# A change to a kernel

A Trainium2 kernel in raw Bass. Each change is traced through the code before it is run; then its result is given, and at the end why.

## The inputs

From the reference program:

~~~python
kernel_name = 'mk_gnn_preln_d1_gnn_r32_c5feb2'
_drawn_inputs = setup_inputs
def setup_inputs(seed: int=0):
    np.random.seed(seed)
    _w = jnp.asarray
    def _rec_inputs():
        import jax
        import jax.numpy as jnp
        _gk = jax.random.key(seed)
        x = -0.000202 + 1 * jax.random.normal(jax.random.fold_in(_gk, 1), (3125, 128), jnp.float32)
        src = jax.random.randint(jax.random.fold_in(_gk, 2), (50000,), 0, 3125, jnp.int32)
        dst = jax.random.randint(jax.random.fold_in(_gk, 3), (50000,), 0, 3125, jnp.int32)
        _o = jnp.argsort(dst, stable=True)
        src = src[_o]
        dst = dst[_o]
        edge_type_16 = jax.random.randint(jax.random.fold_in(_gk, 12), (50000,), 0, 16, jnp.int32)
        node_type_8 = jax.random.randint(jax.random.fold_in(_gk, 13), (3125,), 0, 8, jnp.int32)
        return (x, src, dst, edge_type_16, node_type_8)
    x, src, dst, edge_type_16, node_type_8 = _rec_inputs()
    def _L0_gnn_setup():
        import jax, jax.numpy as jnp
        import numpy as np
        N_NODES = 50000
        N_EDGES = 20000
        D = 128
        N_RELS = 16
        N_NTYPES = 8
        key = jax.random.key(seed)
        ks = jax.random.split(key, 9)
        return {'feats': jax.random.normal(ks[0], (N_NODES, D), dtype=jnp.float32), 'W_edge': jax.random.normal(ks[1], (N_RELS, D, D), dtype=jnp.float32) / np.sqrt(D), 'b_edge': jax.random.normal(ks[2], (N_RELS, D), dtype=jnp.float32) * 0.02, 'W_node': jax.random.normal(ks[3], (N_NTYPES, D, D), dtype=jnp.float32) / np.sqrt(D), 'b_node': jax.random.normal(ks[4], (N_NTYPES, D), dtype=jnp.float32) * 0.02, 'src': jax.random.randint(ks[5], (N_EDGES,), 0, N_NODES, dtype=jnp.int32), 'dst': jax.random.randint(ks[6], (N_EDGES,), 0, N_NODES, dtype=jnp.int32), 'ntypes': jax.random.randint(ks[7], (N_NODES,), 0, N_NTYPES, dtype=jnp.int32), 'etypes': jax.random.randint(ks[8], (N_EDGES,), 0, N_RELS, dtype=jnp.int32)}
    _L0_gnn_all = _L0_gnn_setup()
    _L0_gnn_in = {k: v for k, v in _L0_gnn_all.items() if k in ('W_edge', 'b_edge', 'W_node', 'b_node')}
    del _L0_gnn_all
    return {'x': x, 'src': src, 'dst': dst, 'edge_type_16': edge_type_16, 'node_type_8': node_type_8, 'L0_gnn_W_edge': _L0_gnn_in['W_edge'], 'L0_gnn_b_edge': _L0_gnn_in['b_edge'], 'L0_gnn_W_node': _L0_gnn_in['W_node'], 'L0_gnn_b_node': _L0_gnn_in['b_node']}
def setup_inputs(seed=0):
    import zlib
    import numpy as np
    out = dict(_drawn_inputs(seed))
    spreads = {}
    factors = {'L0_gnn_b_node': 7.548}
    for name, (base, spread) in spreads.items():
        noise = np.random.default_rng([zlib.crc32(name.encode()), seed]).standard_normal(out[name].shape)
        drawn = base * np.exp(spread * noise) if base else spread * noise
        out[name] = jnp.asarray(drawn.astype(out[name].dtype))
    for name, factor in factors.items():
        out[name] = (out[name] * factor).astype(out[name].dtype)
    return out
~~~

## The kernel

This version passes the check below. Parts that the changes do not touch are left out, as marked.

~~~python
import concourse.bass as bass
from concourse import mybir
from contextlib import ExitStack
F32, F16, I32, BF16 = mybir.dt.float32, mybir.dt.float16, mybir.dt.int32, mybir.dt.bfloat16
ALU = mybir.AluOpType
ACT = mybir.ActivationFunctionType
AX = mybir.AxisListType
def gnn_layer(nc, x, src, dst, etype, ntype, w_edge, b_edge, w_node, b_node, out):
    N, D = x.shape
    E = src.shape[0]
    R = w_edge.shape[0]
    K = w_node.shape[0]
    P = 128
    NB = (N + P - 1) // P
    SEG = 8
    NLAST = N - (NB - 1) * P
# ... lines 17 to 25 left out
    PPB = 8
    LATE = 3
    BODY = 4 * PPB
# ... lines 29 to 35 stand in the diff
    assert MID <= 2048
    FETCH_PARTS = ((0, 9), (9, 17), (17, NB))
    assert 2 * (LATE + ITERS * BODY) <= NTF
    PADTYPE = 64
    PER = BODY + 2
    QUADS = (NT + 3) // 4
    WQ = 44
    CB = 7
    CA = 5
    CITERS = QUADS // (2 * CB)
    assert CITERS * 2 * CB == QUADS and 2 * QUADS == PAIRS and CB * WQ <= 512
    CN = NB * P + WQ
    RCW = NB * R * P // P
    PIECES = 3
# ... lines 50 to 56 stand in the diff
    with ctx:
        def sb(name, shape, dt):
            return ctx.enter_context(nc.sbuf_tensor(name, shape, dt))
        def ps(name, shape, dt=F32):
            return ctx.enter_context(nc.psum_tensor(name, shape, dt))
        def sem(name):
            return ctx.enter_context(nc.semaphore(name))
        xs = sb("xs", [P, NB, D], F32)
        hh = sb("hh", [P, NB, 2 * D], F16)
        union_a = sb("union_a", [P, 2 * R * P], F32)
        hf = union_a[:, 0:NB * D].rearrange("p (b d) -> p b d", d=D)
        Sn = union_a[:, :].rearrange("p (q t n) -> p q t n", q=2, t=R)
        union_b = sb("union_b", [P, 2 * R * P], F32)
        MROWS = 3 * CH + 1
# ... lines 71 to 78 stand in the diff
        stats = sb("stats", [P, NB, 6], F32)
        mv = sb("mv", [P, NB, 2], F32)
        rstd = sb("rstd", [P, NB], F32)
# ... lines 82 to 106 left out
        kcol = sb("kcol", [P, 1], F32)
        wmask = sb("wmask", [P, NB, K], F32)
        w_all = sb("w_all", [P, R + K, D], F32)
        bias = sb("bias", [P, D], F32)
        bsel = sb("bsel", [P, NB * P], F32)
        S = sb("S", [P, R, RING + W], F32)
        G = sb("G", [P, 2 * (BODY + LATE), 2 * D], F16)
# ... lines 114 to 118 left out
        count_of = union_b[:, CN:CN + WQ * 2 * CB].bitcast(F16).rearrange("p (n c) -> p n c", n=WQ)
# ... lines 120 to 125 left out
        dg = sb("dg", [P, 2, K, P], F16)
        hN = sb("hN", [P, 2, K, P], F32)
        viol = hN[:, :, :, :].rearrange("p q k n -> p (q k n)")
        bs = sb("bs", [64, 2, P], F32)
        os_ = sb("os", [P, 2, D], F32)
        nt_row = G[:, :, :].rearrange("p s d -> p (s d)").bitcast(I32)[:, 0:NB * P]
        goh = G[:, 8:8 + R * P // (2 * D), :].rearrange("p s d -> p (s d)")
# ... lines 133 to 141 left out
        node_ps = ps("node_ps", [P, K, P])
        out_ps = ps("out_ps", [P, 512])
        node_flat = node_ps[:, :, :].rearrange("p k n -> p (k n)")
# ... lines 145 to 150 stand in the diff
        ntrow_in = sem("ntrow_in")
        consts = sem("consts")
        vstep = sem("vstep")
        var_ready = sem("var_ready")
        std_ready = sem("std_ready")
        rstd_ready = sem("rstd_ready")
        hi_done = sem("hi_done")
        et_out = sem("et_out")
# ... lines 159 to 167 stand in the diff
        h_ready = sem("h_ready")
        h_stored = sem("h_stored")
        src_ready = sem("src_ready")
# ... lines 171 to 174 left out
        zeroed_s = sem("zeroed_s")
        mask_ready = sem("mask_ready")
        cvec = sem("cvec")
        c_oh = sem("c_oh")
        c_mm = sem("c_mm")
        c_out = sem("c_out")
        c_out_v = sem("c_out_v")
# ... lines 182 to 186 left out
        pair_mm = sem("pair_mm")
        s_add = sem("s_add")
        rc_in = [sem("rc_in0"), sem("rc_in1")]
        scaled = sem("scaled")
# ... lines 191 to 193 left out
        zeroed = sem("zeroed")
        dg_ready = sem("dg_ready")
        node_mm = sem("node_mm")
        hn_ready = sem("hn_ready")
        out_mm = sem("out_mm")
        fin = sem("fin")
        os_free = sem("os_free")
        row_in = [sem("row_in0"), sem("row_in1")]
        row_used = sem("row_used")
        count_set = sem("count_set")
        fetch_oh = sem("fetch_oh")
        fetch_mm = sem("fetch_mm")
        fetched = sem("fetched")
# ... lines 207 to 211 left out
        g_mm = sem("g_mm")
        g_blk = sem("g_blk")
# ... lines 214 to 216 left out
        def sp_load_rc(sp, b, p):
            sp.wait_ge(scaled, b + 1)
# ... lines 219 to 223 left out
        def sp_load_row(sp, f, p):
            sp.wait_ge(row_used, f + 1)
# ... lines 226 to 229 left out
        def dve_fetch(dve, b, p, use, part):
            if part == 0:
                dve.wait_ge(row_in[p], (use + 1) * 16)
                nc.vector.tensor_scalar(src_r16[:, p, :], src_row[:, p, :], float(-MID), None,
                                        ALU.add).then_inc(row_used, 1)
                dve.wait_ge(fetch_mm, b + 1)
                dve.wait_ge(row_used, b + 3)
            first, end = FETCH_PARTS[part]
            nc.vector.tensor_tensor(fetch[:, first:end, :],
                                    src_r16[:, p:p + 1, :].to_broadcast([P, end - first, P]),
                                    node_of[:, first:end, :], ALU.is_equal).then_inc(fetch_oh, 1)
        def pe_fetch(pe, b, part):
            pe.wait_ge(fetch_oh, 3 * b + part + 1)
            if part == 0:
                pe.wait_ge(fetched, b + 1)
            for k in range(*FETCH_PARTS[part]):
                last = nc.tensor.matmul(misc[:, 0:2 * D], fetch[:, k, :], hh[:, k, :],
                                        start=(k == 0), stop=(k == NB - 1))
            if part == 2:
                last.then_inc(fetch_mm, 1)
        def act_fetch(act, b):
            act.wait_ge(fetch_mm, b + 2)
            nc.scalar.activation(G[:, 2 * slot_of(fetch_pair(b)) + 1, :], misc[:, 0:2 * D],
                                 ACT.Copy).then_inc(fetched, 1)
# ... lines 254 to 259 left out
        def sp_store(sp, b, p, use, rows=P):
            sp.wait_ge(fin, b + 3)
            sp.dma_start(out[bass.ds(b * P, rows), :], os_[0:rows, p, :]).then_inc(stored[p], 16)
            sp.wait_ge(stored[p], (use + 1) * 16)
            sp.sem_inc(os_free, 1)
        def act_node(act, b, p):
            act.wait_ge(node_mm, b + 1)
            for k in range(K):
                last = nc.scalar.activation(dg[:, p, k, :], id16[:, :], ACT.Copy,
                                            scale=wmask[:, bass.ds(b, 1), k])
            last.then_inc(dg_ready, 1)
# ... lines 271 to 279 stand in the diff
        def act_zero_quarters(act, b, r):
            act.wait_ge(quart, 4 * (b + 1))
            nc.scalar.activation(S[:, :, r * P:(r + 1) * P], zeros3, ACT.Copy).then_inc(zeroed, 1)
        def pe_node(pe, b, p):
            pe.wait_ge(dg_ready, b + 1)
            pe.wait_ge(hn_ready, b + 1)
            for half in range(2):
                kk = slice(half * K // 2, (half + 1) * K // 2)
                for part in range(2):
                    last = nc.tensor.matmul(node_ps[:, kk, :],
                                            hh[:, bass.ds(b, 1), part * D:(part + 1) * D].rearrange("p o d -> p (o d)"),
                                            dg[:, p, kk, :], start=(part == 0), stop=(part == 1))
            last.then_inc(node_mm, 1)
# ... lines 293 to 298 stand in the diff
                nc.tensor.matmul(into[0:rows, 0:D], hN[:, p, k, 0:rows], w_all[:, R + k, :],
                                 start=(k == 0), stop=False)
            nc.tensor.matmul(into[0:rows, 0:D], bs[0:40, p, 0:rows], bias[0:40, :], start=False, stop=False)
        def pe_out_edge(pe, b, p, half, into=None, rows=P):
            into = out_ps if into is None else into
            if half == 0:
                pe.wait_ge(scaled, b + 3)
            for t in range(half * R // 2, (half + 1) * R // 2):
                last = nc.tensor.matmul(into[0:rows, 0:D], Sn[:, p, t, 0:rows], w_all[:, t, :],
                                        start=False, stop=(t == R - 1))
            if half == 1:
                last.then_inc(out_mm, 1)
        def pe_out_quarters(pe, b, p, half, into=None, rows=P):
            into = out_ps if into is None else into
            pe.wait_ge(quart, 4 * b + 2 * half + 2)
            for t in range(half * R // 2, (half + 1) * R // 2):
                last = nc.tensor.matmul(into[0:rows, 0:D], Sn[:, p, t, 0:rows], w_all[:, t, :],
                                        start=False, stop=(t == R - 1))
# ... lines 317 to 323 stand in the diff
                b, v = k // PPB, k % PPB
                if b >= 1 and v in quarter_steps(b - 1):
                    users.append(("quarter", 4 * (b - 1) + quarter_steps(b - 1).index(v)))
                users.append(("pair", LATE + k))
# ... lines 328 to 332 left out
        place = {user: k for k, user in enumerate(users)}
        def bank_of(user):
            return acc[place[user] % 4]
        def added_upto(pair):
            if pair < LATE:
                return pair + 1
            i, u = (pair - LATE) // BODY, (pair - LATE) % BODY
            return LATE + i * PER + u + 1
        def wait_bank(pe, user):
            k = place[user] - 4
            if k >= 0:
                kind, n = users[k]
                if kind == "pair":
# ... lines 346 to 360 left out
        def dve_scale(dve, b, p, r, use, rows=P):
            dve.wait_ge(rc_in[p], (use + 1) * 16)
            dve.wait_ge(out_mm, b + 1)
            if rows == P:
                dve.wait_ge(zeroed, b + 1)
            nc.vector.tensor_tensor(Sn[:, p, :, 0:rows], S[:, :, r * P:r * P + rows], rcb[:, p, :, 0:rows],
                                    ALU.mult).then_inc(scaled, 1)
        def dve_quarter(dve, b, q, adds, rows=P):
            user = ("quarter", 4 * b + q)
            if q == 0:
                dve.wait_ge(out_mm, b + 1)
                if rows == P:
                    dve.wait_ge(zeroed, b + 1)
# ... lines 374 to 379 left out
        def dve_finish(dve, b, p, result=None, rows=P):
            result = out_ps if result is None else result
            dve.wait_ge(out_mm, b + 3)
            dve.wait_ge(os_free, b + 1)
            nc.vector.scalar_tensor_tensor(os_[0:rows, p, :], result[0:rows, 0:D], 0.0,
                                           xs[0:rows, bass.ds(b, 1), :].rearrange("p o d -> p (o d)"),
                                           ALU.max, ALU.add).then_inc(fin, 1)
# ... lines 387 to 403 left out
        def gather(pool, slot, index, done):
            nc.gpsimd.indirect_dma_start(
                out=G[:, slot, :], out_offset=None, in_=h_table[:, :],
                in_offset=bass.IndirectOffsetOnAxis(ap=index, axis=0)).then_inc(done, 16)
        block = ctx.enter_context(nc.Block())
        @block.sync
        def _(sp):
# ... lines 411 to 416 left out
            sp.dma_start(xs[0:NLAST, NB - 1, :], x[(NB - 1) * P:N, :]).then_inc(x_in[4], 16)
            for k, c in enumerate((4, 0, 1, 2, 3)):
                sp.wait_ge(h_ready, k + 1)
                sp.dma_start(h_table[5 * c * P:5 * (c + 1) * P, :].rearrange("(b p) d -> p b d", p=P),
                             hh[:, 5 * c:5 * (c + 1), :]).then_inc(h_stored, 16)
            sp.dma_start(w_all[:, 0:R, :], w_edge.rearrange("t d f -> d t f")).then_inc(w_in, 16)
            sp.dma_start(w_all[:, R:R + K, :], w_node.rearrange("t d f -> d t f")).then_inc(w_in, 16)
            sp.wait_ge(consts, 2)
            sp.dma_start(bias[0:R, :], b_edge[:, :]).then_inc(w_in, 16)
            sp.dma_start(bias[32:32 + K, :], b_node[:, :]).then_inc(w_in, 16)
            sp.wait_ge(flag_ready, 1)
            bad = sp.value_load(flag[0:1, 0:1], min_val=0, max_val=FLAG_MAX)
# ... lines 429 to 442 stand in the diff
                for b in range(NB - 1):
                    if 2 <= b + 1 < NB - 2:
# ... lines 445 to 451 left out
            with sp.Else():
                def one(b, p, use, rows=P):
                    sp.wait_ge(g_rc, b + 1)
                    sp.dma_start(rc_table[bass.ds(b, 1)].rearrange("o t n -> (o t) n"),
# ... lines 456 to 466 left out
        def _(pool):
# ... lines 468 to 483 left out
            nc.gpsimd.iota(kcol[32:64, :], pattern=[[0, 1]], base=0, channel_multiplier=1,
                           allow_small_or_imprecise_dtypes=True).then_inc(consts, 1)
            pool.wait_ge(consts, 6)
# ... lines 487 to 493 stand in the diff
                for a in range(2):
                    gather(pool, 2 * slot_of(j) + a, src_t[:, 2 * j + a:2 * j + a + 1],
# ... lines 496 to 498 left out
            with pool.If(bad < 1):
                for pair in range(LATE, PAIRS):
                    if pair >= SLOTS:
                        pool.wait_ge(pair_mm, BODY + pair - SLOTS + 1)
                        pool.sem_inc(issuing, 1)
                    for a in range(2):
                        if not is_fetched(pair, a):
                            n = gathers_upto(pair, a)
                            gather(pool, 2 * slot_of(pair) + a, src_t[:, 2 * pair + a:2 * pair + a + 1], landed[n % TURN])
            with pool.Else():
                pool.wait_ge(mask_ready, 1)
                for s in range(0, NB, SEG):
                    with pool.Fori(0, min(SEG, NB - s) * NT) as n:
                        pool.wait_ge(g_src, s * NT + n + 1)
# ... lines 513 to 519 stand in the diff
            nc.scalar.activation(vv[:, 1, :], vv[:, 1, :], ACT.Sqrt)
            row = 0
            for arr in (src, dst, etype):
                act.dma_start(meta_i[:, row:row + CH - 1, :],
                              arr[0:(CH - 1) * P * P].rearrange("(c p e) -> p c e", p=P, e=P)
                              ).then_inc(meta_in, 16)
                full = NTF - (CH - 1) * P
                act.dma_start(meta_i[0:full, row + CH - 1, :],
                              arr[(CH - 1) * P * P:NTF * P].rearrange("(p e) -> p e", e=P)
                              ).then_inc(meta_in, 16)
                act.dma_start(meta_i[full:full + 1, row + CH - 1, 0:ELAST],
                              arr[NTF * P:E].rearrange("(o e) -> o e", o=1)).then_inc(meta_in, 16)
                row += CH
            act.dma_start(meta_i[0:NB - 1, row, :],
                          ntype[0:(NB - 1) * P].rearrange("(p e) -> p e", e=P)).then_inc(meta_in, 16)
            act.dma_start(meta_i[NB - 1:NB, row, 0:NLAST],
                          ntype[(NB - 1) * P:N].rearrange("(o e) -> o e", o=1)).then_inc(meta_in, 16)
# ... lines 537 to 543 stand in the diff
                last.then_inc(relu_done, 1)
            def high(c):
                act.wait_ge(relu_done, c + 1)
                nc.scalar.activation(hh[:, 5 * c:5 * c + 5, 0:D], hf[:, 5 * c:5 * c + 5, :],
                                     ACT.Copy).then_inc(hi_done, 1)
# ... lines 549 to 558 stand in the diff
            relu(3)
            high(2)
            high(3)
            nc.scalar.activation(src_t[:, :], acc[0][:, 0:TC], ACT.Copy).then_inc(src_ready, 1)
            act.wait_ge(meta_tr, 4)
# ... lines 564 to 571 stand in the diff
            nc.scalar.activation(count_of, iota_w[:, 0:WQ].unsqueeze(2).to_broadcast([P, WQ, 4 * CB]),
                                 ACT.Copy).then_inc(count_set, 1)
            for buf in cnt_q:
                nc.scalar.activation(buf, zcol[0:R, :].to_broadcast([R, CN]), ACT.Copy).then_inc(cnt_zeroed, 1)
# ... lines 576 to 578 left out
            with act.If(bad < 1):
                act.wait_ge(seg_ready, 1)
                act.wait_ge(cnt_zeroed, 2)
                for i in range(CITERS):
                    for q in range(2):
                        batch = 2 * i + q
                        at = windows(quad_i, batch * CB, CA, mybir.EngineType.Activation)
                        act.wait_ge(c_mm, batch + 2)
                        for v in range(CA):
                            last = nc.scalar.activation(cnt_q[(q + v) % 2][:, bass.ds(at[v], WQ)],
# ... lines 589 to 603 stand in the diff
                body(0, True)
# ... lines 605 to 612 stand in the diff
                        act.wait_ge(g_mm, n + 1)
                        nc.scalar.activation(src_s[:, 0:1], src_t[:, bass.ds(t, 1)],
                                             ACT.Copy).then_inc(g_src, 1)
                def one(b, p):
                    sweep(b)
# ... lines 618 to 623 stand in the diff
                    one(2 * i + 1, 1)
# ... lines 625 to 630 stand in the diff
                for c in range(CH):
                    last = nc.tensor.transpose(acc[a][:, c * P:(c + 1) * P], meta_f[:, a * CH + c, :], id32[:, :])
                last.then_inc(meta_tr, 1)
            nc.tensor.transpose(misc[:, 0:P], meta_f[:, 3 * CH, :], id32[:, :]).then_inc(meta_tr, 1)
# ... lines 635 to 637 left out
            pe.wait_ge(viol_ready, 1)
            pe.wait_ge(et_out, 3)
            nc.tensor.matmul(misc[0:1, 256:257], ones[:, 0:1], nviol[:, 1:2],
# ... lines 641 to 652 stand in the diff
                def count(batch):
                    q = batch % 2
                    pe.wait_ge(c_oh, batch + 1)
                    if batch >= 2:
                        pe.wait_ge(c_out, batch)
                        pe.wait_ge(c_out_v, batch)
# ... lines 659 to 664 left out
                    last.then_inc(c_mm, 1)
                def sums(pair, o):
# ... lines 667 to 673 left out
                    for a, w in ((1, W), (0, W0)):
                        for part in range(2):
                            last = nc.tensor.matmul(window[:, :, 0:w],
                                                    G[:, 2 * g_slot + a, part * D:(part + 1) * D],
                                                    oh[:, o, a, 0:R * w].rearrange("p (t n) -> p t n", n=w),
                                                    start=(a == 1 and part == 0), stop=(a == 0 and part == 1))
                    last.then_inc(pair_mm, 1)
                for j in range(LATE):
# ... lines 682 to 685 left out
                def body(i, first):
                    for u in range(BODY):
                        g, v = u // PPB, u % PPB
                        before = not (first and g == 0)
                        if v == PPB - 1 and before:
                            pe.wait_ge(fetched, 4 * i + g + 1)
# ... lines 692 to 694 left out
                        if first and LATE + u == CITERS:
                            pe.wait_ge(c_out, 2 * CITERS + 1)
                            pe.wait_ge(c_out_v, 2 * CITERS + 1)
# ... lines 698 to 725 left out
            with pe.Else():
                pe.wait_ge(w_in, 64)
                def tile(s, n, first, last_tile):
                    pe.wait_ge(g_rows[s // SEG], (n - s * NT + 1) * 16)
                    pe.wait_ge(g_oh, n + 1)
                    for q in range(4):
                        for part in range(2):
                            nc.tensor.matmul(acc[q][:, :], G[:, 0, part * D:(part + 1) * D],
                                             goh[:, q * 512:(q + 1) * 512],
                                             start=first and part == 0, stop=last_tile and part == 1)
                    nc.tensor.matmul(misc[0:R, 0:P], gt[:, :], gn[:, :],
                                     start=first, stop=last_tile).then_inc(g_mm, 1)
                def one(s, b, p):
                    pe.wait_ge(g_blk, b + 1)
# ... lines 740 to 751 left out
        def _(dve):
            steps = [0]
            def own(ins):
                ins.then_inc(vstep, 1)
                steps[0] += 1
            def settle():
                dve.wait_ge(vstep, steps[0])
            nc.vector.memset(xs[:, NB - 1, :], 0.0)
            nc.vector.memset(vv[:, 1, :], 1.0)
# ... lines 761 to 767 stand in the diff
                    own(nc.vector.bn_stats(stats[:, b, :], xs[:, b, :]))
                settle()
                for b in range(5 * c, 5 * c + 5):
                    own(nc.vector.bn_aggr(mv[:, b, :], stats[:, b, :]))
            def variance(part):
                settle()
                nc.vector.tensor_scalar(vv[:, 0, PARTS[part]], mv[:, PARTS[part], 1], 1e-5, None,
                                        ALU.add).then_inc(var_ready, 1)
            def inverse(part):
                bb = PARTS[part]
                var, r, t = (vv[:, k, bb] for k in range(3))
                dve.wait_ge(var_ready, part + 1)
                dve.wait_ge(std_ready, part + 1)
                own(nc.vector.reciprocal(r, t))
                settle()
                own(nc.vector.scalar_tensor_tensor(t, r, -0.5 * H_SCALE, r, ALU.mult, ALU.mult))
                settle()
                own(nc.vector.tensor_tensor(t, t, var, ALU.mult))
                settle()
                own(nc.vector.scalar_tensor_tensor(rstd[:, bb], t, 1.5 * H_SCALE, r, ALU.add, ALU.mult))
                settle()
                nc.vector.scalar_tensor_tensor(nmr[:, bb], mv[:, bb, 0], -1.0, rstd[:, bb],
                                               ALU.mult, ALU.mult).then_inc(rstd_ready, 1)
            def split(c):
# ... lines 792 to 814 stand in the diff
            settle()
            own(nc.vector.tensor_scalar(hh[:, 20:25, 0:D], hf[:, 20:25, :], 0.0, None, ALU.max))
            settle()
            nc.vector.scalar_tensor_tensor(hh[:, 20:25, D:2 * D], hf[:, 20:25, :], 0.0, hh[:, 20:25, 0:D],
# ... lines 819 to 824 left out
            own(nc.vector.tensor_tensor(rel[:, :].rearrange("p (j a) -> p j a", a=2),
                                        dst_t[:, :].rearrange("p (j a) -> p j a", a=2),
                                        base_b[:, :].unsqueeze(2).to_broadcast([P, TC // 2, 2]), ALU.subtract))
            own(nc.vector.tensor_tensor(relq[:, :].rearrange("p (j a) -> p j a", a=4),
# ... lines 829 to 836 left out
            own(nc.vector.tensor_tensor(viol[:, V2:V3], base_b[:, 0:PAIRS], pair16[:, :], ALU.subtract))
            own(nc.vector.tensor_copy(quad_f[:, :], base_b[:, 0:2 * QUADS:2]))
            settle()
            own(nc.vector.tensor_tensor(viol[:, V3:V4], quad_f[:, 2:QUADS], quad_f[:, 0:QUADS - 2],
                                        ALU.subtract))
            settle()
            def in_range(cols, values, low, high):
                own(nc.vector.tensor_scalar(viol[:, cols], values, -0.5 * (low + high), 2.0 / (high - low + 1),
                                            ALU.add, ALU.mult))
            in_range(slice(0, V1 // 2), rel[:, 0:V1:2], 0, W0 - 1)
            in_range(slice(V1 // 2, V1), rel[:, 1:V1:2], 0, W - 1)
            in_range(slice(V1, V2), relq[:, :], 0, WQ - 1)
            in_range(slice(V2, V3), viol[:, V2:V3], -16 * LATE, AHEAD)
            in_range(slice(V3, V4), viol[:, V3:V4], WQ, 2 * N)
            settle()
            own(nc.vector.tensor_reduce(nviol[:, 0:1], viol[:, 0:V4], AX.X, ALU.max, apply_absolute_value=True))
            settle()
# ... lines 854 to 856 left out
            own(nc.vector.tensor_copy(base_i[:, :], dst_t[0:1, 0:TC:2]))
            own(nc.vector.tensor_copy(quad_i[:, :], dst_t[0:1, 0:4 * QUADS:4]))
            settle()
            own(nc.vector.tensor_scalar(ring_i[:, :], base_i[:, :], RING - 1, None, ALU.bitwise_and))
            dve.wait_ge(et_out, 3)
            own(nc.vector.scalar_tensor_tensor(seg[:, 0:TC:2], et_t[:, 0:TC:2], float(W0), rel[:, 0:TC:2],
                                               ALU.mult, ALU.add))
            settle()
            nc.vector.scalar_tensor_tensor(seg[:, 1:TC:2], et_t[:, 1:TC:2], float(W), rel[:, 1:TC:2],
# ... lines 866 to 881 stand in the diff
                nc.vector.tensor_scalar(ind, count, 1.0, None, ALU.min).then_inc(cvec, 1)
                nc.vector.tensor_scalar(rc, count, 1.0, H_SCALE, ALU.max, ALU.mult).then_inc(cvec, 1)
                dve.wait_ge(cvec, steps_before + 2)
                nc.vector.reciprocal(rc, rc).then_inc(done, 1)
            with dve.If(bad < 1):
                DVE = mybir.EngineType.DVE
                def count_oh(batch, q):
                    c0 = batch * 4 * CB
                    for one_hots, column, n in ((tcnt, et16, R), (ncnt, relq, WQ)):
                        last = nc.vector.tensor_tensor(
                            one_hots[:, q, :, :],
                            column[:, bass.ds(c0, 4 * CB)].unsqueeze(1).to_broadcast([P, n, 4 * CB]),
                            count_of[:, 0:n, :], ALU.is_equal)
                    last.then_inc(c_oh, 1)
                def count_out(batch, at):
                    q = batch % 2
                    for v in range(CA, CB):
                        last = nc.vector.tensor_copy(cnt_q[(q + v) % 2][:, bass.ds(at[v - CA], WQ)],
                                                     count_v[q][:, v * WQ:(v + 1) * WQ])
                    last.then_inc(c_out_v, 1)
                def count_step(batch):
                    at = windows(quad_i, batch * CB + CA, CB - CA, DVE)
                    dve.wait_ge(c_mm, batch + 2)
                    if batch + 2 < 2 * CITERS:
# ... lines 906 to 911 left out
                def onehot(o, cols):
                    for a, width in ((0, R * W0), (1, R * W)):
                        last = nc.vector.tensor_scalar(oh[:, o, a, 0:width], iota_w[:, 0:width], cols[:, a:a + 1],
                                                       None, ALU.is_equal)
                    last.then_inc(oh_ready, 1)
                def add(pair, at, adds):
                    dve.wait_ge(pair_mm, BODY + pair + 1)
                    dve.wait_ge(s_add, adds)
                    span = S[:, :, bass.ds(at, W)]
                    nc.vector.tensor_tensor(span, span,
                                            bank_of(("pair", pair))[:, 0:R * W].rearrange("p (t n) -> p t n", n=W),
                                            ALU.add).then_inc(s_add, 1)
# ... lines 924 to 927 left out
                at = windows(ring_i, 0, LATE, DVE)
                for j in range(LATE):
                    ahead = j + LATE
                    count_step(2 * j)
                    count_step(2 * j + 1)
# ... lines 933 to 957 stand in the diff
                    done = 0
                    for u in range(BODY):
                        pair = LATE + i * BODY + u
                        g, v = u // PPB, u % PPB
                        if u % 4 == 0:
                            at = windows(ring_i, LATE + i * BODY + u, 4, DVE)
                        ahead = pair + 3
# ... lines 965 to 975 stand in the diff
                            dve_quarter(dve, b - 1, quarter_steps(b - 1).index(v), n0 + done)
                        onehot((u + 3) % 4, seg[:, 2 * ahead:2 * ahead + 2])
# ... lines 978 to 981 left out
                        add(pair, at[u % 4], n0 + done)
                        done += 1
                        if u == BODY - 1:
                            dve.wait_ge(zeroed, 4 * i + g + 1)
                            dve.wait_ge(s_add, n0 + done)
                            nc.vector.tensor_tensor(S[:, :, 0:W], S[:, :, 0:W], S[:, :, RING:RING + W],
                                                    ALU.add).then_inc(s_add, 1)
# ... lines 989 to 1001 left out
                for q in range(4):
                    dve_quarter(dve, NB - 2, q, LATE + ITERS * PER)
                add(PAIRS - 1, at[0], LATE + ITERS * PER)
                for q in range(4):
                    dve_quarter(dve, NB - 1, q, LATE + ITERS * PER + 1, NLAST)
# ... lines 1007 to 1012 stand in the diff
                    n = b * NT + t
                    v0 = 1 + b + n * GV
                    def done(k):
                        dve.wait_ge(g_vec, v0 + k)
                    dve.wait_ge(g_mm, n + 1)
                    done(0)
                    d, v, lo, hi, col = (gcol[:, k:k + 1] for k in range(5))
                    nc.vector.tensor_tensor(v, dst_t[:, bass.ds(t, 1)], bbase[:, 0:1],
# ... lines 1021 to 1024 left out
                    nc.vector.scalar_tensor_tensor(col, et_t[:, bass.ds(t, 1)], float(P), v,
                                                   ALU.mult, ALU.add).then_inc(g_vec, 1)
                    done(4)
                    nc.vector.scalar_tensor_tensor(d, col, 1.0, lo, ALU.add, ALU.mult).then_inc(g_vec, 1)
# ... lines 1029 to 1031 left out
                    nc.vector.tensor_scalar(goh[:, :], iota1[:, :], d, None, ALU.is_equal)
                    nc.vector.tensor_scalar(gn[:, :], iota_w[:, 0:P], v, None, ALU.is_equal)
                    nc.vector.tensor_scalar(gt[:, :], iota_w[:, 0:R], et_t[:, bass.ds(t, 1)], None,
                                            ALU.is_equal).then_inc(g_oh, 1)
                def one(b, p, use):
                    with dve.Fori(0, NT) as t:
                        tile(b, t)
                    dve.wait_ge(g_mm, (b + 1) * NT + 1)
                    dve.wait_ge(zeroed, b + 1)
# ... lines 1041 to 1046 left out
                    nc.vector.tensor_scalar(bbase[:, 0:1], bbase[:, 0:1], float(P), None,
                                            ALU.add).then_inc(g_vec, 1)
                    dve.sem_inc(g_blk, 1)
# ... lines 1050 to 1073 left out
~~~

## The check

Each version is built for the chip and then run in the instruction-level simulator with its race detector on. The run must end, and the outputs must be finite and agree with the reference within bounds. A version can fail by a data race, a semaphore race, a deadlock, NaN or inf, wrong values, a read of memory that it has not written, or a refusal by the build. The simulator fills memory that was never written with NaN and refuses most reads of bytes that still belong to an earlier tile. The race detector takes semaphore waits and drains, with what follows from them, as order. Queue order serves between TensorE's matmuls and transposes, except in the row-tile case below; on another engine it does not order a compute instruction's write after an earlier compute instruction's read, whatever the distance. It also counts as data races, when nothing orders them, two engines on one PSUM bank and 32-partition quadrant, reads included; two matmuls from different row tiles of one tiling mode into one bank and quadrant; and two Pool instructions in which different Q7 cores both read or both write the same 16 partitions, the cores being counted from each operand's start partition. A wait on an engine's compute instruction covers its earlier compute instructions. Most reads of SBUF or PSUM bytes last written under another tensor's name are refused, padding included.

## Change 1, to the kernel above

~~~diff
--- before.py
+++ after.py
@@ -29,7 +29,7 @@
     ITERS = (PAIRS - LATE) // BODY
     assert PAIRS - LATE - ITERS * BODY == 1 and NB == 4 * ITERS + 1 and R * W <= 512
     AHEAD = 128
-    SLOTS = 12
+    SLOTS = 16
     TURN = 2 * SLOTS
     H_SCALE = 4096.0
     MID = NB * P // 2
@@ -50,7 +50,8 @@
     BLK = R * P
     QT = R // 4
     h_table = nc.dram_tensor("h_table", (NB * P, 2 * D), F16, kind="Internal").ap()
-    cnt_table = nc.dram_tensor("cnt_table", (NB, R, P), F32, kind="Internal").ap()
+    cnt_tables = [nc.dram_tensor(f"cnt_table{q}", (NB, R, P), F32, kind="Internal").ap() for q in range(2)]
+    ind_table = nc.dram_tensor("ind_table", (NB, R, P), F32, kind="Internal").ap()
     rc_table = nc.dram_tensor("rc_table", (NB, R, P), F32, kind="Internal").ap()
     piece_table = nc.dram_tensor("piece_table", (PIECES, NB * BLK), BF16, kind="Internal").ap()
     ctx = ExitStack()
@@ -71,8 +72,8 @@
         meta_i = union_b[:, 0:MROWS * P].bitcast(I32).rearrange("p (c e) -> p c e", e=P)
         meta_f = union_b[:, MROWS * P:2 * MROWS * P].rearrange("p (c e) -> p c e", e=P)
         cnt_q = [union_b[0:R, 0:CN], union_a[0:R, 0:CN]]
-        cnt = cnt_q[0]
         rc_w = union_a[:, CN:CN + RCW]
+        rc_w2 = union_a[:, CN + RCW:CN + 2 * RCW]
         rcb = union_b[:, :].rearrange("p (q t n) -> p q t n", q=2, t=R)
         pieces = union_b[0:PIECES, :].bitcast(BF16).rearrange("p (h c) -> p h c", h=2)
         rc_p = sb("rc_p", [P, PIECES, RCW], BF16)
@@ -145,6 +146,8 @@
         count_a = [misc[0:R, :], node_flat[0:R, 0:512]]
         count_v = [out_ps[0:R, :], node_flat[0:R, 512:1024]]
         xpad_set = sem("xpad_set")
+        row_padded = sem("row_padded")
+        rows_masked = sem("rows_masked")
         x_in = [sem(f"x_in{c}") for c in range(5)]
         meta_in = sem("meta_in")
         w_in = sem("w_in")
@@ -159,9 +162,13 @@
         relu_done = sem("relu_done")
         meta_cast = sem("meta_cast")
         cnt_zeroed = sem("cnt_zeroed")
-        cnt_ready = sem("cnt_ready")
         cnt_moved = sem("cnt_moved")
+        cnt_back = sem("cnt_back")
         ind_ready = sem("ind_ready")
+        ind_moved = sem("ind_moved")
+        ind_in = sem("ind_in")
+        hi_pool = sem("hi_pool")
+        bs_ready = sem("bs_ready")
         meta_tr = sem("meta_tr")
         dst_out = sem("dst_out")
         base_bc = sem("base_bc")
@@ -271,9 +278,10 @@
         def act_node_out(act, b, p):
             act.wait_ge(node_mm, b + 3)
             act.wait_ge(out_mm, b + 1)
-            nc.scalar.activation(bs[0:40, p, :], bsel[0:40, bass.ds(b * P, P)], ACT.Copy)
             nc.scalar.activation(hN[:, p, :, :], node_ps[:, :, :], ACT.Copy,
                                  scale=1.0 / H_SCALE).then_inc(hn_ready, 1)
+        def act_bias(act, b, p):
+            nc.scalar.activation(bs[0:40, p, :], bsel[0:40, bass.ds(b * P, P)], ACT.Copy).then_inc(bs_ready, 1)
         def act_zero(act, b, r):
             act.wait_ge(scaled, b + 3)
             nc.scalar.activation(S[:, :, r * P:(r + 1) * P], zeros3, ACT.Copy).then_inc(zeroed, 1)
@@ -293,6 +301,7 @@
         def pe_out_node(pe, b, p, into=None, rows=P):
             into = out_ps if into is None else into
             pe.wait_ge(hn_ready, b + 2)
+            pe.wait_ge(bs_ready, b + 1)
             if into is out_ps:
                 pe.wait_ge(fin, b + 2)
             for k in range(K):
@@ -317,7 +326,7 @@
             if half == 1:
                 last.then_inc(out_mm, 1)
         def quarter_steps(b):
-            return (2, 3, 4, 5) if b == 0 else (0, 1, 2, 3)
+            return (3, 4, 5, 6) if b == 0 else (0, 1, 2, 3)
         def bank_order():
             users = [("pair", j) for j in range(LATE)]
             for k in range(ITERS * BODY):
@@ -429,14 +438,22 @@
             with sp.If(bad < 1):
                 sp_load_row(sp, 0, 0)
                 sp_load_row(sp, 1, 1)
-                sp.wait_ge(cnt_ready, 1)
-                sp.dma_start(cnt_table.rearrange("b t n -> t b n"),
-                             cnt[:, 0:NB * P].rearrange("t (b n) -> t b n", n=P)).then_inc(cnt_moved, 16)
-                sp.wait_ge(cnt_moved, 16)
+                sp.wait_ge(c_out, 2 * CITERS + 1)
+                sp.wait_ge(c_out_v, 2 * CITERS + 1)
                 wide = "b t n -> (b t n)"
-                sp.dma_start(rc_w, cnt_table.rearrange(wide).rearrange("(p c) -> p c", p=P)).then_inc(cnt_moved, 16)
+                for q in range(2):
+                    sp.dma_start(cnt_tables[q].rearrange("b t n -> t b n"),
+                                 cnt_q[q][:, 0:NB * P].rearrange("t (b n) -> t b n", n=P)).then_inc(cnt_moved, 16)
+                sp.wait_ge(cnt_moved, 32)
+                for q, part in enumerate((rc_w, rc_w2)):
+                    sp.dma_start(part, cnt_tables[q].rearrange(wide).rearrange("(p c) -> p c", p=P)).then_inc(cnt_back, 16)
+                sp.wait_ge(ind_ready, 1)
+                sp.dma_start(ind_table.rearrange(wide).rearrange("(p c) -> p c", p=P), rc_w2).then_inc(ind_moved, 16)
                 sp.wait_ge(rc_ready, 1)
                 sp.dma_start(piece_table.rearrange("k (p c) -> p k c", p=P), rc_p[:, :, :]).then_inc(rc_stored, 16)
+                sp.wait_ge(ind_moved, 16)
+                sp.dma_start(bsel[0:R, :].rearrange("t (b n) -> t b n", n=P),
+                             ind_table.rearrange("b t n -> t b n")).then_inc(ind_in, 16)
                 sp.wait_ge(rc_stored, 16)
                 sp_load_pieces(sp, 0)
                 sp_load_pieces(sp, 1)
@@ -487,7 +504,19 @@
             nc.gpsimd.iota(node_col[:, :], pattern=[[P, NB]], base=-MID, channel_multiplier=1,
                            allow_small_or_imprecise_dtypes=True)
             nc.gpsimd.memset(S[:, :, :], 0.0).then_inc(zeroed_s, 1)
+            pool.wait_ge(meta_in, 16 * 11)
+            nc.gpsimd.tensor_copy(meta_f[:, :, :], meta_i[:, :, :]).then_inc(meta_cast, 1)
             nc.gpsimd.memset(bsel[0:64, :], 0.0).then_inc(zeroed_s, 1)
+            for c in range(2):
+                pool.wait_ge(relu_done, c + 1)
+                nc.gpsimd.tensor_copy(hh[:, 5 * c:5 * c + 5, 0:D], hf[:, 5 * c:5 * c + 5, :]).then_inc(hi_pool, 1)
+            pool.wait_ge(ntrow_in, 16)
+            pool.wait_ge(row_padded, 1)
+            pool.wait_ge(zeroed_s, 2)
+            pool.wait_ge(hi_pool, 2)
+            nc.gpsimd.tensor_scalar(bsel[32:32 + K, :], nt_row[32:32 + K, :], kcol[32:32 + K, :], None,
+                                    ALU.is_equal).then_inc(rows_masked, 1)
+            pool.wait_ge(rows_masked, 1)
             pool.wait_ge(src_ready, 1)
             pool.wait_ge(h_stored, 16 * 5)
             for j in range(LATE):
@@ -513,7 +542,7 @@
                         pool.sem_inc(issuing, 1)
                         gather(pool, 0, src_s[:, 0:1], g_rows[s // SEG])
                         pool.wait_ge(g_rows[s // SEG], (n + 1) * 16)
-        PARTS = [slice(0, 15), slice(15, NB)]
+        PARTS = [slice(0, 10), slice(10, 20), slice(20, NB)]
         @block.scalar
         def _(act):
             act.wait_ge(xpad_set, 1)
@@ -537,7 +566,7 @@
             act.dma_start(nt_row[32:32 + K, 0:N],
                           ntype.rearrange("(o n) -> o n", o=1).to_broadcast([K, N])).then_inc(ntrow_in, 16)
             def relu(c):
-                act.wait_ge(rstd_ready, 1 if c < 3 else 2)
+                act.wait_ge(rstd_ready, c // 2 + 1)
                 for b in range(5 * c, 5 * c + 5):
                     last = nc.scalar.activation(hf[:, b, :], xs[:, b, :], ACT.Relu, scale=rstd[:, b:b + 1],
                                                 bias=nmr[:, b:b + 1])
@@ -549,10 +578,13 @@
             def std(part):
                 act.wait_ge(var_ready, part + 1)
                 nc.scalar.activation(vv[:, 2, PARTS[part]], vv[:, 0, PARTS[part]], ACT.Sqrt).then_inc(std_ready, 1)
+            for s in (zeroed, hn_ready, fetched):
+                act.sem_inc(s, 1)
             std(0)
             relu(0)
             std(1)
             relu(1)
+            std(2)
             relu(2)
             act.wait_ge(meta_tr, 2)
             nc.scalar.activation(dst_t[:, :], acc[1][:, :], ACT.Copy).then_inc(dst_out, 1)
@@ -564,8 +596,6 @@
             nc.scalar.activation(et_t[:, :], acc[2][:, :], ACT.Copy).then_inc(et_out, 1)
             nc.scalar.activation(et16[:, :], acc[2][:, 0:4 * QUADS], ACT.Copy).then_inc(et_out, 1)
             nc.scalar.activation(nt_t[:, :], misc[:, 0:NB], ACT.Copy).then_inc(et_out, 1)
-            for s in (zeroed, hn_ready, fetched):
-                act.sem_inc(s, 1)
             act.wait_ge(consts, 6)
             act.wait_ge(meta_tr, 4)
             act.wait_ge(h_ready, 5)
@@ -589,15 +619,18 @@
                                                         count_a[q][:, v * WQ:(v + 1) * WQ], ACT.Copy)
                         last.then_inc(c_out, 1)
                 act.wait_ge(mask_ready, 1)
+                act.wait_ge(rows_masked, 1)
                 act_node(act, 0, 0)
                 nc.scalar.activation(node_of, node_col[:, :].unsqueeze(2).to_broadcast([P, NB, P]),
                                      ACT.Copy).then_inc(count_set, 1)
-                act.wait_ge(ind_ready, 1)
                 def body(i, first):
                     for g in range(4):
                         b = 4 * i + g
                         act_node_out(act, b, g % 2)
                         act_node(act, b + 1, (g + 1) % 2)
+                        if b == 0:
+                            act.wait_ge(ind_in, 16)
+                        act_bias(act, b, g % 2)
                         if b >= 1:
                             act_fetch(act, b - 1)
                             act_zero_quarters(act, b - 1, (g - 1) % 4)
@@ -605,8 +638,10 @@
                 for i in range(1, ITERS):
                     body(i, False)
                 act_node_out(act, NB - 1, 0)
+                act_bias(act, NB - 1, 0)
             with act.Else():
                 act.wait_ge(mask_ready, 1)
+                act.wait_ge(rows_masked, 1)
                 def sweep(b):
                     with act.Fori(0, NT) as t:
                         n = b * NT + t
@@ -618,6 +653,7 @@
                     act_node(act, b, p)
                     act.wait_ge(g_rc, b + 1)
                     act_node_out(act, b, p)
+                    act_bias(act, b, p)
                     act_zero(act, b, p)
                 with act.Fori(0, (NB - 1) // 2) as i:
                     one(2 * i, 0)
@@ -625,6 +661,12 @@
                 one(NB - 1, 0)
         @block.tensor
         def _(pe):
+            for s in (node_mm, out_mm):
+                pe.sem_inc(s, 2)
+            pe.sem_inc(fetch_mm, 1)
+            pe.sem_inc(pair_mm, BODY)
+            for s in (c_mm, g_mm):
+                pe.sem_inc(s, 1)
             pe.wait_ge(consts, 3)
             pe.wait_ge(meta_cast, 1)
             for a in range(3):
@@ -641,12 +683,6 @@
                              start=True, stop=True).then_inc(viol_sum, 1)
             pe.wait_ge(h_ready, 5)
             pe.wait_ge(src_ready, 1)
-            for s in (node_mm, out_mm):
-                pe.sem_inc(s, 2)
-            pe.sem_inc(fetch_mm, 1)
-            pe.sem_inc(pair_mm, BODY)
-            for s in (c_mm, g_mm):
-                pe.sem_inc(s, 1)
             pe.wait_ge(flag_ready, 1)
             bad = pe.value_load(flag[0:1, 0:1], min_val=0, max_val=FLAG_MAX)
             with pe.If(bad < 1):
@@ -761,7 +797,11 @@
             for row, value in ((CH - 1, 0), (2 * CH - 1, N - 1), (3 * CH - 1, PADTYPE), (3 * CH, PADTYPE)):
                 last = nc.vector.memset(meta_i[:, row, :], value)
             last.then_inc(xpad_set, 1)
-            own(nc.vector.memset(nt_row[32:64, N:NB * P], PADTYPE))
+            nc.vector.memset(nt_row[32:64, N:NB * P], PADTYPE).then_inc(row_padded, 1)
+            for s in (scaled, fin, os_free, row_used):
+                dve.sem_inc(s, 2)
+            for s in (c_out, c_out_v, g_blk):
+                dve.sem_inc(s, 1)
             def chunk(c):
                 dve.wait_ge(x_in[c], 32 if c == 4 else 16)
                 for b in range(5 * c, 5 * c + 5):
@@ -792,23 +832,23 @@
                 bb = slice(5 * c, 5 * c + 5)
                 dve.wait_ge(relu_done, c + 1)
                 if c < 2:
-                    own(nc.vector.tensor_copy(hh[:, bb, 0:D], hf[:, bb, :]))
-                    settle()
+                    dve.wait_ge(hi_pool, c + 1)
                 else:
                     dve.wait_ge(hi_done, c - 1)
                 nc.vector.tensor_tensor(hh[:, bb, D:2 * D], hf[:, bb, :], hh[:, bb, 0:D],
                                         ALU.subtract).then_inc(h_ready, 1)
-            for c in range(3):
-                chunk(c)
+            chunk(0)
+            chunk(1)
             variance(0)
+            chunk(2)
+            inverse(0)
             chunk(3)
-            inverse(0)
+            variance(1)
             chunk(4)
-            variance(1)
-            dve.wait_ge(meta_in, 16 * 11)
-            nc.vector.tensor_copy(meta_f[:, :, :], meta_i[:, :, :]).then_inc(meta_cast, 1)
+            variance(2)
             inverse(1)
-            dve.wait_ge(rstd_ready, 2)
+            inverse(2)
+            dve.wait_ge(rstd_ready, 3)
             for b in range(20, 25):
                 own(nc.vector.tensor_scalar(hf[:, b, :], xs[:, b, :], mv[:, b, 0:1], rstd[:, b:b + 1],
                                             ALU.subtract, ALU.mult))
@@ -866,16 +906,9 @@
                                            ALU.mult, ALU.add).then_inc(seg_ready, 1)
             own(nc.vector.tensor_tensor(wmask[:, :, :], nt_t[:, :].unsqueeze(2).to_broadcast([P, NB, K]),
                                         iota_w[:, 0:K].unsqueeze(1).to_broadcast([P, NB, K]), ALU.is_equal))
-            dve.wait_ge(ntrow_in, 16)
-            dve.wait_ge(zeroed_s, 2)
-            own(nc.vector.tensor_scalar(bsel[32:32 + K, :], nt_row[32:32 + K, :], kcol[32:32 + K, :], None,
-                                        ALU.is_equal))
             settle()
             dve.sem_inc(mask_ready, 1)
-            for s in (scaled, fin, os_free, row_used):
-                dve.sem_inc(s, 2)
-            for s in (c_out, c_out_v, g_blk):
-                dve.sem_inc(s, 1)
+            dve.wait_ge(zeroed_s, 2)
             dve.wait_ge(flag_ready, 1)
             bad = dve.value_load(flag[0:1, 0:1], min_val=0, max_val=FLAG_MAX)
             def rc_of(rc, ind, count, steps_before, done):
@@ -933,25 +966,21 @@
                     onehot(j, seg[:, 2 * ahead:2 * ahead + 2])
                     add(j, at[j], j)
                 def counts_sum():
-                    dve.wait_ge(c_out, 2 * CITERS + 1)
-                    dve.wait_ge(c_out_v, 2 * CITERS + 1)
-                    nc.vector.tensor_tensor(cnt[:, 0:NB * P], cnt[:, 0:NB * P], cnt_q[1][:, 0:NB * P],
-                                            ALU.add).then_inc(cnt_ready, 1)
-                def counts_present():
-                    dve.wait_ge(cnt_ready, 1)
-                    nc.vector.tensor_scalar(bsel[0:R, :], cnt[:, 0:NB * P], 1.0, None, ALU.min).then_inc(ind_ready, 1)
+                    dve.wait_ge(cnt_back, 32)
+                    nc.vector.tensor_tensor(rc_w, rc_w, rc_w2, ALU.add).then_inc(cvec, 1)
+                    dve.wait_ge(cvec, 1)
+                    nc.vector.tensor_scalar(rc_w2, rc_w, 1.0, None, ALU.min).then_inc(ind_ready, 1)
                 def counts_inverse():
-                    dve.wait_ge(cnt_moved, 32)
                     nc.vector.tensor_scalar(rc_w, rc_w, 1.0, H_SCALE, ALU.max, ALU.mult).then_inc(cvec, 1)
-                    dve.wait_ge(cvec, 1)
+                    dve.wait_ge(cvec, 2)
                     nc.vector.reciprocal(rc_w, rc_w).then_inc(cvec, 1)
-                    dve.wait_ge(cvec, 2)
+                    dve.wait_ge(cvec, 3)
                     nc.vector.tensor_copy(rc_p[:, 0, :], rc_w).then_inc(cvec, 1)
-                    dve.wait_ge(cvec, 3)
+                    dve.wait_ge(cvec, 4)
                     nc.vector.tensor_tensor(rc_w, rc_w, rc_p[:, 0, :], ALU.subtract).then_inc(cvec, 1)
-                    dve.wait_ge(cvec, 4)
+                    dve.wait_ge(cvec, 5)
                     nc.vector.tensor_copy(rc_p[:, 1, :], rc_w).then_inc(cvec, 1)
-                    dve.wait_ge(cvec, 5)
+                    dve.wait_ge(cvec, 6)
                     nc.vector.tensor_tensor(rc_p[:, 2, :], rc_w, rc_p[:, 1, :], ALU.subtract).then_inc(rc_ready, 1)
                 def body(i, first):
                     n0 = LATE + i * PER
@@ -965,11 +994,8 @@
                         if first and LATE + u < CITERS:
                             count_step(2 * (LATE + u))
                             count_step(2 * (LATE + u) + 1)
-                        if first and LATE + u == CITERS:
+                        if first and LATE + u == CITERS + 2:
                             counts_sum()
-                        if first and LATE + u == CITERS + 1:
-                            counts_present()
-                        if first and LATE + u == CITERS + 3:
                             counts_inverse()
                         b = 4 * i + g
                         if b >= 1 and v in quarter_steps(b - 1):
@@ -1007,6 +1033,7 @@
                 dve_finish(dve, NB - 2, 1)
                 dve_finish(dve, NB - 1, 0, misc, NLAST)
             with dve.Else():
+                dve.wait_ge(rows_masked, 1)
                 nc.vector.memset(bbase[:, 0:1], 0.0).then_inc(g_vec, 1)
                 GV = 6
                 def tile(b, t):
~~~

### Trace

1. The diff in order, no judgement.
- `SLOTS` 12 to 16, so `TURN` 24 to 32 (gathers in flight, `landed`).
- `cnt_table` becomes `cnt_tables[0..1]`, plus `ind_table` in DRAM.
- `cnt` dropped; `rc_w2 = union_a[:, CN + RCW:CN + 2 * RCW]`.
- New semaphores `row_padded`, `rows_masked`, `cnt_back`, `ind_moved`, `ind_in`, `hi_pool`, `bs_ready`; `cnt_ready` dropped.
- `act_bias` split out of `act_node_out`; `pe_out_node` waits `bs_ready`.
- `quarter_steps(0)` becomes (3,4,5,6).
- SP stores both count tables, loads them into `rc_w` and `rc_w2`, stores and reloads the indicator into `bsel[0:R]`.
- Pool takes over the `meta_f` cast, two `hh` copies and the node rows of `bsel`.
- `PARTS` has three parts; `relu`, `std`, `variance`, `inverse` are re-ordered.
- Initial `sem_inc`s move to the starts of ACT, PE and DVE.
- ACT waits `rows_masked`, and `ind_in` at b = 0.
- `counts_sum` and `counts_inverse` run back to back at `LATE + u == CITERS + 2`; the general branch gains a `rows_masked` wait.

2. Sizes. E = 50000 gives NT = 391 tiles, QUADS = 98, PAIRS = 196, CITERS = 98/14 = 7, ITERS = 6, NB = 25. CN = 3200 + 44 = 3244 and RCW = 400. `rc_w` is columns 3244 to 3644 and `rc_w2` 3644 to 4044 of `union_a`, which has 4096. Both fit and are disjoint from `cnt_q[1]` at 0 to 3244. 128 * 400 = 51200 = 25 * 16 * 128, so the flat views match.

3. Normalisation. Do three parts cross-wait? ACT runs std(0), relu(0) on `rstd_ready` 1, std(1), relu(1) on 1, std(2), relu(2) on 2. DVE runs variance(0), inverse(0), variance(1), variance(2), inverse(1), inverse(2). inverse(2) needs `std_ready` 3, which needs only relu(1) before it. Chunks 0 and 1 are blocks 0 to 9, part 0; chunks 2 and 3 are blocks 10 to 19, part 1; DVE's own blocks 20 to 24 follow `dve.wait_ge(rstd_ready, 3)`. No cycle.

4. Pool work. The cast waits `meta_in` 16*11, and the ACT DMAs number 3*3 + 2 = 11. They follow `xpad_set`, so the padding is included. The `hh` copies wait `relu_done`; DVE reads their result after `hi_pool` c+1. The mask starts at partition 32, so its core 0 touches partitions another core served in the memset and copies. `zeroed_s` 2 and `hi_pool` 2 are waited first, which orders both. `nt_row` bytes come from the DMA (`ntrow_in`) and the memset (`row_padded`), and `kcol` is covered by `consts` 6. All operands are SBUF. `nt_row` aliases G slots 0 to 24; Pool's gathers follow `pool.wait_ge(rows_masked, 1)`, and ACT and general-branch DVE wait it too.

5. Moved initial increments. Do any let a write pass early? DVE gives `c_out` its 1 before any `var_ready`, and ACT's real `c_out` increments come after waits on `var_ready`, so the order is fixed. `zeroed`, `hn_ready`, `fetched` are incremented only by ACT, and the PE group only by PE. ACT's first `hN` write is behind `mask_ready`, after the `viol` reads.

6. `SLOTS` = 16. Pair 16 waits `pair_mm` 32 + 1, so pair 0 is consumed. Reuse of a `landed` entry goes back 32 gathers, at least 16 pairs, and a middle pair 100 waits for pair 84's matmul. The definition of `slot_of` is left out; G holds 35 pairs of rows. No overlap is shown.

7. Counts through DRAM. SP waits `c_out` and `c_out_v` at 15, which is 1 + 14 batches. Two stores bring `cnt_moved` to 32, and two loads bring `cnt_back` to 32. DVE waits `cnt_back` 32. Writes of `Sn[:, 0]` over `cnt_q[1]` begin at b = 1, v = 3, u = 11, after u = 6 where the counts are taken. That order closes the alias.

8. The indicator. `bsel[0:R]` is loaded after `ind_moved` 16, itself after `ind_ready`, which DVE raises after waiting `zeroed_s` 2. ACT reads it after `ind_in` 16. `bs[p]` reuse is guarded by `out_mm` b+1 in the preceding `act_node_out`. `bs_ready` reaches b+1 per block including NB-1.

9. The DVE sequence at u = 6, expanded:
 - A: `nc.vector.tensor_tensor(rc_w, rc_w, rc_w2, ALU.add).then_inc(cvec, 1)`
 - `dve.wait_ge(cvec, 1)`
 - B: `nc.vector.tensor_scalar(rc_w2, rc_w, 1.0, None, ALU.min).then_inc(ind_ready, 1)`
 - C: `nc.vector.tensor_scalar(rc_w, rc_w, 1.0, H_SCALE, ALU.max, ALU.mult).then_inc(cvec, 1)`
 - `dve.wait_ge(cvec, 2)`

 A to B is ordered by `cvec` 1, for the read of `rc_w` and the write over `rc_w2`. Is B's read of `rc_w` ordered before C's write of `rc_w`? B raises only `ind_ready`, whose waiter is SP. The removed `dve.wait_ge(cnt_moved, 32)` stood at the head of `counts_inverse`, and nothing replaces it. `counts_sum()` and `counts_inverse()` are adjacent calls, so no drain or wait stands between. The wait on `cvec` 1 names A, issued before B. C's wait `cvec` 2 comes after C. The check does not accept queue order on the Vector engine for a write after an earlier read. The Trainium skill's VectorE page describes a pipeline flush between ops, but that is no explicit drain or semaphore wait. The same 128 x 400 floats are read by B and overwritten by C, unordered.

10. Does another path order them? SP after `ind_ready` starts the `ind_table` store, and DVE waits for nothing from SP before C. None exists. The remaining chain, `cvec` 2 to 6, matches its producers one by one: C is 2, the reciprocal 3, the copy 4, the subtract 5, the second copy 6.

11. Hang risk. ACT stops at b = 0 for `ind_in`, which needs DVE at u = 6. PE's block-0 output placement is in left-out lines, as are its `pe_out_quarters` steps. Printed `quarter_steps` feeds both `bank_order` and DVE, so the bank order stays consistent. Nothing printed closes a cycle.

12. Weighing. Data movement, aliases and counts hold elsewhere. The one firm fault is the unordered write after read on `rc_w` between B and C, present on every schedule of the fast branch, even though the values would likely come out right. The only rival is a hang in left-out PE lines, merely possible. The forecast is a data race report on `rc_w` in `union_a`.

Verdict before the run: it fails with a data race (chance of passing: 8 in 100).

### Result

The version passed the check. It also gave the right result on a Trainium2 chip.

## Why change 1 passed

A near version failed with a data race:

~~~text
RaceCondition: Serialization hazard (Pool instruction with Q7 core 0 reading SBUF partitions 32-47 then Pool instruction with Q7 core 2 reading SBUF partitions 32-47): the earlier instruction is Pool instruction #22 and engine Pool is only synchronized with Pool instructions through #21 when the current instruction issues; two Q7 cores both reading, or both writing, the same 16 SBUF partitions at the same time can corrupt data and hang the Pool engine (seen on trn2 hardware). Make the Pool engine wait for the earlier instruction's completion before it issues the current one.
Earlier instruction:
[cut]
~~~

From that version to this one:

~~~diff
--- before.py
+++ after.py
@@ -148,4 +148,5 @@
         xpad_set = sem("xpad_set")
         row_padded = sem("row_padded")
+        rows_masked = sem("rows_masked")
         x_in = [sem(f"x_in{c}") for c in range(5)]
         meta_in = sem("meta_in")
@@ -515,5 +516,6 @@
             pool.wait_ge(hi_pool, 2)
             nc.gpsimd.tensor_scalar(bsel[32:32 + K, :], nt_row[32:32 + K, :], kcol[32:32 + K, :], None,
-                                    ALU.is_equal).then_inc(mask_ready, 1)
+                                    ALU.is_equal).then_inc(rows_masked, 1)
+            pool.wait_ge(rows_masked, 1)
             pool.wait_ge(src_ready, 1)
             pool.wait_ge(h_stored, 16 * 5)
@@ -534,5 +536,5 @@
                             gather(pool, 2 * slot_of(pair) + a, src_t[:, 2 * pair + a:2 * pair + a + 1], landed[n % TURN])
             with pool.Else():
-                pool.wait_ge(mask_ready, 2)
+                pool.wait_ge(mask_ready, 1)
                 for s in range(0, NB, SEG):
                     with pool.Fori(0, min(SEG, NB - s) * NT) as n:
@@ -617,5 +619,6 @@
                                                         count_a[q][:, v * WQ:(v + 1) * WQ], ACT.Copy)
                         last.then_inc(c_out, 1)
-                act.wait_ge(mask_ready, 2)
+                act.wait_ge(mask_ready, 1)
+                act.wait_ge(rows_masked, 1)
                 act_node(act, 0, 0)
                 nc.scalar.activation(node_of, node_col[:, :].unsqueeze(2).to_broadcast([P, NB, P]),
@@ -638,5 +641,6 @@
                 act_bias(act, NB - 1, 0)
             with act.Else():
-                act.wait_ge(mask_ready, 2)
+                act.wait_ge(mask_ready, 1)
+                act.wait_ge(rows_masked, 1)
                 def sweep(b):
                     with act.Fori(0, NT) as t:
@@ -1030,4 +1034,5 @@
                 dve_finish(dve, NB - 1, 0, misc, NLAST)
             with dve.Else():
+                dve.wait_ge(rows_masked, 1)
                 nc.vector.memset(bbase[:, 0:1], 0.0).then_inc(g_vec, 1)
                 GV = 6
~~~

The easiest place to break is Pool's new node mask. `nc.gpsimd.tensor_scalar(bsel[32:32 + K, :], nt_row[32:32 + K, :], ...)` starts at partition 32, so core 0 reads partitions 32-47. The later gathers take their index from `src_t[:, ...]`, which starts at partition 0, so there core 2 serves 32-47. `pool.wait_ge(rows_masked, 1)` separates them. The waits on `src_ready` and `h_stored` do not name the mask's completion.

The near version lacked that line. Its message reports core 0, then core 2, both reading 32-47, with Pool synchronized only through #21. Instruction #22 is likely the mask and the later one likely the first gather. The deciding rule, from the check and the message, is that two cores may not both read the same 16 partitions unordered.

The separate semaphore matters too. DVE also raises `mask_ready`, so a wait for 1 on it would not name Pool's increment, and a wait for 2, as the near version used elsewhere, would hold Pool's gathers for DVE's mask as well. In the general branch the same wait holds the gathers into slot 0 off `nt_row`, which aliases `G`. `dve.wait_ge(rows_masked, 1)` does so for `goh` in the general branch.

The reuse of `rc_w` on DVE has no wait, yet neither run printed reports it. Why the detector accepts it is not shown. On the chip this version gave the right result.

The trace in hindsight. Step 9 went wrong. It took `nc.vector.tensor_scalar(rc_w2, rc_w, ...)` followed by the in-place `nc.vector.tensor_scalar(rc_w, rc_w, ...)` for a race almost certain to be reported. The missing wait was read correctly and follows from the stated check, but the run contradicts the verdict. The printed code does not show why. Step 9 also set aside the flush on the VectorE page. That page warns of stale reads after writes, not of a write overtaking an earlier read. Step 12 repeated the fault as firm.

Step 4 compared the mask's cores only with the earlier memset and copies. For the gathers it quoted `pool.wait_ge(rows_masked, 1)` only as protection of the `G` alias. Start 32 against start 0 in `src_t[:, 2 * j + a:2 * j + a + 1]` would have shown the core conflict on the later side.

Step 7 named only `Sn[:, 0]`. `rc_w`, `rc_w2` and the end of `cnt_q[1]` lie under `Sn[:, 1]`. SP's store of `rc_w2` is waited for by `sp.wait_ge(ind_moved, 16)` before the piece loads; the lines that would tie DVE's `Sn` writes to those loads are left out.

To carry over. When a compute instruction on a partition slice is moved to Pool, compare its cores, counted from each operand's start, with the Pool instructions before and after it, gathers included. Where different cores both read or both write the same 16 partitions, require on Pool an explicit drain between the two, or a wait for a semaphore count that cannot be reached without the earlier one's completion.
